# A change to a kernel

A Trainium2 kernel in raw Bass. Each change is traced through the code before it is run; then its result is given, and at the end why.

## The inputs

From the reference program:

~~~python
kernel_name = 'mk_adaln_ffn_d1_seqx_r2_d1fd78'
~~~

The reference program's inputs, by name, type and shape:

~~~text
x: float32 [8, 512, 1024]
cond_2048: float32 [8, 1024]
L0_cond_Wq: float32 [512, 512]
L0_cond_Wk: float32 [512, 512]
L0_cond_Wv: float32 [512, 512]
L0_cond_b: float32 [1]
L0_ffn_weight: int8 [1024, 1024]
L0_ffn_w_scale: float32 [1024, 1]
L0_ffn_bias: float32 [1024]
~~~

## The kernel

This version passes the check below. Parts that the changes do not touch are left out, as marked.

~~~python
from contextlib import ExitStack
import concourse.bass as bass
from concourse import mybir
ALU = mybir.AluOpType
ACT = mybir.ActivationFunctionType
AX_X = mybir.AxisListType.X
F32 = mybir.dt.float32
F32R = mybir.dt.float32r
BF16 = mybir.dt.bfloat16
F16 = mybir.dt.float16
I8 = mybir.dt.int8
I32 = mybir.dt.int32
P = 128
B, C, T = 8, 512, 1024
H, DH = 16, 32
GH = P // DH
G = H // GH
STEPS = B * G
CT = C // P
TT = T // P
N = 512
QH = T // N
NEG = -1e30
LIFT = 2.0 ** 33
EPS = 1e-07
MAGIC = 1.5 * 2.0 ** 23
ROW_BIAS = 3 * DH
ROW_MAX = ROW_BIAS + 2
ROWS = ROW_MAX + 2
# ... lines 30 to 33 left out
RING = 8
PAIRS_OF_TILES = ((0, 1), (2, 3))
FIRST, ADDED = 4, (1, 3, 5, 6)
ADDS = len(ADDED)
FREED = {FIRST: 1, **{tile: k + 1 for k, tile in enumerate(ADDED)}}
READ_BY = {a: i for i, (a, b) in enumerate(PAIRS_OF_TILES)}
SUMMED_BY = {b: i for i, (a, b) in enumerate(PAIRS_OF_TILES)}
LAST_POOLED = 4
OWN = 20
EARLY = (UNITS - OWN) // 2
SUMS_1, TURN_Q, FFN, SUMS_0 = 23, 47, 51, 55
EXTRAS = (SUMS_1, TURN_Q, FFN, SUMS_0)
USES = [use for t in range(1, UNITS, 2) for use in ((("max", t), ("extra", t)) if t in EXTRAS else (("max", t),))]
# ... lines 47 to 52 stand in the diff
def score_bank(t):
    return (t - (t > SUMS_1)) % SCORES
def score_before(t):
    if t == SUMS_1 + 1:
        return t - 1
    return t - 4 if SUMS_1 + 1 < t < SUMS_1 + 1 + SCORES else t - SCORES
def max_of_slot(s, t):
    return (s + 1, (t - OWN) // 2) if t >= OWN else (s, (t + UNITS - OWN) // 2)
def has_max(t, main, ahead):
    return main and (ahead or t < OWN)
def load_q(eng, qk_d, q_stack, s, par, half, k, loaded):
    part = (0, 0, 1)[k]
    rows = qk_d[part][bass.ds(s * P, P), half * N:(half + 1) * N].rearrange("(h r) t -> r h t", h=GH)
    eng.dma_start(q_stack[par][k * DH:(k + 1) * DH, half, :, :].bitcast(F32), rows).then_inc(loaded[par], 16)
def load_k(eng, qk_d, k_stack, s, par, k, loaded):
    part = (2, 3, 2)[k]
    rows = qk_d[part][bass.ds(s * P, P), :].rearrange("(h r) t -> r h t", h=GH)
    eng.dma_start(k_stack[par][k * DH:(k + 1) * DH, :, :].bitcast(F32), rows).then_inc(loaded[par], 16)
def load_bias(eng, bias_d, k_stack, s, par, part, loaded):
# ... lines 72 to 79 stand in the diff
                   k_stack[par][0:ROW_MAX, h, half * N:(half + 1) * N], start=True, stop=True)
    if half == 1:
        mm.then_inc(rowmax_done, 1)
def reduce_max(nc, dve, ring, neg_max, s, pair, rowmax_done, neg_max_done):
    dve.wait_ge(rowmax_done, PAIRS * s + pair + 1)
    nc.vector.tensor_reduce(neg_max[:, pair // CHUNK, pair % CHUNK:pair % CHUNK + 1], ring[:, :],
                            AX_X, ALU.max, negate=True).then_inc(neg_max_done, 1)
def turn_max(pe, buf, neg_max, ident, s, chunk, neg_max_done, maxT_done):
    pe.wait_ge(neg_max_done, PAIRS * s + CHUNK * (chunk + 1))
    pe.transpose(buf[0:CHUNK, 0:P], neg_max[:, chunk, :], ident[:, :]).then_inc(maxT_done, 1)
def high_max(nc, act, buf, max_hi, s, chunk, maxT_done, max_rows, max_hi_done):
    act.wait_ge(maxT_done, 2 * s + chunk + 1)
    wait(act, max_rows[chunk], MAX_ROWS * s)
    nc.scalar.activation(max_hi[:, chunk, :], buf[0:CHUNK, 0:P], ACT.Copy).then_inc(max_hi_done, 1)
def low_max(nc, dve, buf, max_hi, max_lo, s, chunk, max_hi_done, max_lo_done):
    dve.wait_ge(max_hi_done, 2 * s + chunk + 1)
    nc.vector.tensor_tensor(max_lo[:, chunk, :], buf[0:CHUNK, 0:P],
                            max_hi[:, chunk, :].bitcast(F32), ALU.subtract).then_inc(max_lo_done, 1)
def store_max(sp, q_stack, max_hi, max_lo, par, chunk, max_rows):
    for part, rows in ((0, max_hi), (1, max_lo)):
        dst = q_stack[par][ROW_MAX + part:ROW_MAX + part + 1, chunk, :, :]
        sp.dma_start(dst.bitcast(F32), rows[:, chunk, :].bitcast(F32)).then_inc(max_rows[chunk], 16)
# ... lines 102 to 113 stand in the diff
        x_hi = [stack[:, :, :].rearrange("p h t -> p (h t)").rearrange("p (a t) -> p a t", a=CT) for stack in k_stack]
        x_lo = [stack[:, :, :, :].rearrange("p a h n -> p (a h n)").rearrange("p (a t) -> p a t", a=CT) for stack in q_stack]
        mask_rep = sb("mask_rep", [P, 2, T], F32)
        k_scaled = sb("k_scaled", [P, 2, N], F32)
        part_hi = sb("part_hi", [P, 2, T], F32R)
        part_lo = sb("part_lo", [P, 2, T], F32R)
        m8 = sb("m8", [B, T], F32)
        b8 = sb("b8", [B, 1], F32)
        bias8 = sb("bias8", [B, T], F32)
        bias_hi = sb("bias_hi", [B, T], F32R)
        bias_lo = m8[:, :].bitcast(F32R)
        w0_loaded = [sem(f"w0_loaded{a}") for a in range(CT)]
        x0_loaded = [sem(f"x0_loaded{a}") for a in range(CT)]
        w_loaded = sem("w_loaded")
        w_hi_done = sem("w_hi_done")
        w_lo_done = sem("w_lo_done")
        x_loaded = sem("x_loaded")
# ... lines 131 to 144 stand in the diff
        bias_c = sem("bias_c")
        bias_hi_done = sem("bias_hi_done")
# ... lines 147 to 164 stand in the diff
                sp.dma_start(w_raw[:, a, :], weights[0][a * P:(a + 1) * P, :]).then_inc(w0_loaded[a], 16)
                sp.dma_start(x_raw[:, a, :], x[a * P:(a + 1) * P, :]).then_inc(x0_loaded[a], 16)
            def load_w(w):
                sp.wait_ge(w_lo_done, CT + w - 1)
                sp.dma_start(w_raw[:, :, :], weights[w].rearrange("(a p) o -> p a o", p=P)).then_inc(w_loaded, 16)
            def load_x(b, par):
                sp.wait_ge(x_lo_done, CT * b)
                sp.wait_ge(x_hi_done, CT * b)
                sp.dma_start(x_raw[:, :, :], x[bass.ds(b * C, C), :].rearrange("(a p) t -> p a t", p=P)).then_inc(x_loaded, 16)
                wait(sp, k_scaled_done, TT * (b - 1))
                sp.dma_start(mask_rep[:, par, :], mask[bass.ds(b, 1), :].to_broadcast([P, T])).then_inc(mask_loaded[par], 16)
            load_w(1)
            sp.dma_start(mask_rep[:, 0, :], mask[0:1, :].to_broadcast([P, T])).then_inc(mask_loaded[0], 16)
# ... lines 178 to 180 left out
            sp.dma_start(b8[:, :], cond_b.rearrange("(o n) -> o n", o=1).to_broadcast([B, 1])).then_inc(small_loaded, 16)
            def batch(b, par, last=False):
                if not last and not (isinstance(b, int) and b == 0):
                    load_x(b + 1, 1 - par)
                for e in range(STAGES):
                    kind, g = divmod(e, CT)
                    done_hi, done_lo = ((q_hi_done, q_lo_done), (k_hi_done, k_lo_done))[kind]
# ... lines 188 to 190 left out
                    sp.dma_start(qk_d[2 * kind][rows, :], part_hi[:, e % 2, :].bitcast(F32)).then_inc(part_stored[e % 2], 16)
                    sp.dma_start(qk_d[2 * kind + 1][rows, :], part_lo[:, e % 2, :].bitcast(F32)).then_inc(part_stored[e % 2], 16)
                for tt in range(TT):
                    if last and tt == TURN_STORE:
                        sp.wait_ge(max_hi_done, 1)
                        sp.wait_ge(max_lo_done, 1)
                        store_max(sp, q_stack, max_hi, max_lo, 0, 0, max_rows)
                    sp.wait_ge(v_done, TT * b + tt + 1)
                    sp.dma_start(v_d[bass.ds(b * G, G), :, tt, :].rearrange("g p o -> p g o"),
                                 v_out[:, tt % 2, :].rearrange("p (g o) -> p g o", g=G)).then_inc(v_stored[tt % 2], 16)
            batch(0, 0)
            sp.wait_ge(w_lo_done, CT + 2)
            sp.dma_start(w8_words, wT.rearrange("(a p) n -> p a n", p=P)).then_inc(fw_loaded, 16)
            sp.dma_start(ws_rep[:, :], w_scale.rearrange("n o -> o n").to_broadcast([P, T])).then_inc(fw_loaded, 16)
            sp.dma_start(fb_rep[:, :], f_bias.rearrange("(o n) -> o n", o=1).to_broadcast([P, T])).then_inc(fw_loaded, 16)
            sp.wait_ge(bias_hi_done, 1)
            sp.wait_ge(bias_lo_done, 1)
            for g in range(G):
                for part, rows in ((0, bias_hi), (1, bias_lo)):
                    sp.dma_start(bias_d[part].rearrange("(b g) t -> g b t", g=G)[g], rows[:, :].bitcast(F32)).then_inc(bias_stored, 16)
            batch(1, 1)
            with sp.Fori(1, B // 2 - 1) as pair:
                for par in range(2):
                    batch(2 * pair + par, par)
            batch(B - 2, 0)
# ... lines 216 to 233 stand in the diff
                a, term = divmod(k, 3)
                wp, xp = ((w_hi, x_hi), (w_hi, x_lo), (w_lo, x_hi))[term]
                if kind < 2:
                    g, th = divmod(i, 2)
                    lhsT = wp[:, kind, a, g * P:(g + 1) * P]
                    rhs = xp[par][:, a, th * N:(th + 1) * N]
                else:
                    lhsT = xp[par][:, a, i * P:(i + 1) * P]
                    rhs = wp[:, kind, a, :]
                return pe.matmul(bank[:, :], lhsT, rhs, start=(k == 0), stop=(k == 3 * CT - 1))
            def batch(b, par, last=False):
                first = isinstance(b, int) and b == 0
                if first:
                    for a in range(CT):
# ... lines 248 to 251 left out
                        for i in range(TT):
                            for k in range(3 * a, 3 * a + 3):
                                mm = product(par, 0, i, k, banks[i])
                            if a == CT - 1:
                                mm.then_inc(proj_done, 1)
                for n in range(TT if first else 0, GROUPS - TT if last else GROUPS):
                    kind, i = divmod(n, TT)
                    if first and i == 0:
                        pe.wait_ge(w_hi_done, CT + kind)
                        pe.wait_ge(w_lo_done, CT + kind)
                    if n == 0:
                        pe.wait_ge(x_hi_done, CT * (b + 1))
                        pe.wait_ge(x_lo_done, CT * (b + 1))
                    if kind == 0:
                        wait(pe, v_done, TT * (b - 1) + i + 1)
                    elif kind == 1:
                        pe.wait_ge(q_lo_done, TT * b + i + 1)
                    else:
                        pe.wait_ge(k_scaled_done, TT * b + i + 1)
                    for k in range(3 * CT):
# ... lines 272 to 277 stand in the diff
                        if i < len(V_BANKS):
                            pe.wait_ge(k_scaled_done, TT * b + V_BANKS[i] + 1)
                        else:
                            pe.wait_ge(v_done, TT * b + i - len(V_BANKS) + 1)
                        for k in range(3 * CT):
                            mm = product(par, 2, i, k, banks[V_BANKS[i % len(V_BANKS)]])
                            if k == 3 * CT - 1:
                                mm.then_inc(proj_done, 1)
                            if k % 2 == 1:
                                pair, half = divmod(i * 3 * CT // 2 + k // 2, 2)
                                if pair < EARLY:
                                    if (pair, half) == (0, 0):
                                        pe.wait_ge(k_scaled_done, TT * b + 7)
                                    if (pair, half) == (CHUNK, 0):
                                        pe.wait_ge(q2_loaded[0], LOADS_Q)
                                    if half == 0:
                                        wait(pe, neg_max_done, pair - 1)
                                    if (pair, half) == (TURN_AFTER, 0):
                                        pe.wait_ge(k_scaled_done, TT * b + 8)
                                        pe.wait_ge(ident_set, 1)
                                        turn_max(pe, TURN_BANK, neg_max, ident, 0, 0, neg_max_done, maxT_done)
                                    row_max(pe, ring[pair % 2], q_stack, k_stack, 0, pair, half, rowmax_done)
            for b in range(2):
                batch(b, b)
            with pe.Fori(1, B // 2 - 1) as pair:
                for par in range(2):
                    batch(2 * pair + par, par)
            batch(B - 2, 0)
            batch(B - 1, 1, last=True)
        @block.scalar
        def _(act):
            def split_x(b, par):
                act.wait_ge(x_loaded, 16 * b)
                for a in range(CT):
                    if a == 0:
                        wait(act, proj_done, GROUPS * (b - 1))
                    nc.scalar.activation(x_hi[par][:, a, :], x_raw[:, a, :], ACT.Copy).then_inc(x_hi_done, 1)
            for a in range(CT):
                act.wait_ge(w0_loaded[a], 16)
                nc.scalar.activation(w_hi[:, 0, a, :], w_raw[:, a, :], ACT.Copy).then_inc(w_hi_done, 1)
                act.wait_ge(x0_loaded[a], 16)
                nc.scalar.activation(x_hi[0][:, a, :], x_raw[:, a, :], ACT.Copy).then_inc(x_hi_done, 1)
            def split_w(w):
                act.wait_ge(w_loaded, 16 * w)
                nc.scalar.activation(w_hi[:, w, :, :], w_raw[:, :, :], ACT.Copy).then_inc(w_hi_done, 1)
            split_w(1)
            def batch(b, par, last=False):
                for n in range(GROUPS):
# ... lines 326 to 328 left out
                    if kind < 2:
                        slot = (kind * CT + g) % 2
                        if th == 0:
                            wait(act, part_stored[slot], 32 * (b * STAGES // 2 + (kind * CT + g) // 2))
                    if kind == 0:
                        act.wait_ge(proj_done, GROUPS * b + n + 1)
# ... lines 335 to 338 left out
                    else:
                        act.wait_ge(proj_done, GROUPS * b + n + 1)
                        wait(act, v_stored[i % 2], 16 * (b * TT // 2 + i // 2))
                        bank = banks[V_BANKS[i % len(V_BANKS)] if last else i]
                        nc.scalar.activation(v_out[:, i % 2, :], bank[:, :], ACT.Copy).then_inc(v_done, 1)
                        if last and i == TURN_STORE - 1:
                            high_max(nc, act, TURN_BANK, max_hi, 0, 0, maxT_done, max_rows, max_hi_done)
                    if n == TT - 1 and isinstance(b, int) and b == 0:
# ... lines 347 to 353 left out
            with act.Fori(1, B // 2 - 1) as pair:
                for par in range(2):
                    batch(2 * pair + par, par)
            batch(B - 2, 0)
            batch(B - 1, 1, last=True)
        @block.vector
        def _(dve):
            for a in range(CT):
                dve.wait_ge(w_hi_done, a + 1)
                nc.vector.tensor_tensor(w_lo[:, 0, a, :], w_raw[:, a, :], w_hi[:, 0, a, :].bitcast(F32),
# ... lines 364 to 367 left out
            def split_w(w):
                dve.wait_ge(w_hi_done, CT + w)
                nc.vector.tensor_tensor(w_lo[:, w, :, :], w_raw[:, :, :], w_hi[:, w, :, :].bitcast(F32),
                                        ALU.subtract).then_inc(w_lo_done, 1)
            split_w(1)
            def batch(b, par):
# ... lines 374 to 379 left out
                if isinstance(b, int) and b == 0:
                    split_w(2)
                for i in range(TT):
                    th = i % 2
                    if i == 0:
                        dve.wait_ge(mask_loaded[par], 16 * (b // 2 + 1) if isinstance(b, int) else 8 * (b - par) + 16)
                    dve.wait_ge(proj_done, GROUPS * b + TT + i + 1)
                    wait(dve, k_lo_done, TT * b + i - 1)
# ... lines 388 to 399 left out
            nc.vector.tensor_scalar(bias8[:, :], bias8[:, :], 1.0 / LIFT, None, ALU.mult).then_inc(bias_c, 1)
# ... lines 401 to 404 left out
            nc.vector.tensor_copy(fw[:, :, :], w8).then_inc(fw_done, 1)
            batch(1, 1)
            with dve.Fori(1, B // 2) as pair:
                for par in range(2):
                    batch(2 * pair + par, par)
            for pair in range(EARLY):
                reduce_max(nc, dve, ring[pair % 2], neg_max, 0, pair, rowmax_done, neg_max_done)
                if pair == TURN_AFTER:
                    low_max(nc, dve, TURN_BANK, max_hi, max_lo, 0, 0, max_hi_done, max_lo_done)
        @block.gpsimd
        def _(pool):
            nc.gpsimd.memset(ident[:, :], 0.0).then_inc(ident_zeroed, 1)
            pool.wait_ge(ident_zeroed, 1)
            nc.gpsimd.affine_select(out=ident[:, :], in_=ident[:, :], compare_op=ALU.not_equal, fill=1.0, base=0,
                                    pattern=[[-1, P]], channel_multiplier=1).then_inc(ident_set, 1)
            def split_x(b, par):
                for a in range(CT):
                    pool.wait_ge(x_hi_done, CT * b + a + 1)
                    nc.gpsimd.tensor_tensor(x_lo[par][:, a, :], x_raw[:, a, :], x_hi[par][:, a, :].bitcast(F32),
                                            ALU.subtract).then_inc(x_lo_done, 1)
# ... lines 425 to 431 stand in the diff
                    g, th = divmod(i, 2)
                    pool.wait_ge(k_hi_done, TT * b + i + 1)
                    nc.gpsimd.tensor_tensor(part_lo[:, g % 2, th * N:(th + 1) * N], k_scaled[:, i % 2, :],
                                            part_hi[:, g % 2, th * N:(th + 1) * N].bitcast(F32),
                                            ALU.subtract).then_inc(k_lo_done, 1)
            for b in range(2):
                batch(b, b)
            with pool.Fori(1, B // 2 - 1) as pair:
                for par in range(2):
                    batch(2 * pair + par, par)
            batch(B - 2, 0)
            batch(B - 1, 1, last=True)
# ... lines 444 to 454 stand in the diff
        sums_turned = sb("sums_turned", [P, N // DH, DH], F32)
        recips = sb("recips", [P, N // DH], F32)
        factor = sb("factor", [P, 2, N], F32)
        y = sb("y", [P, T], F32)
        q_int = sb("q_int", [P, T], BF16)
        qT = sb("qT", [P, TT, P], BF16)
        absmax = sb("absmax", [P, 2], F32)
        floor = sb("floor", [P, 1], F32)
        scale = sb("scale", [P, 1], F32)
        inv_scale = sb("inv_scale", [P, 1], F32)
        prod = sb("prod", [P, 2, N], F32)
        half16 = sb("half16", [P, 2, N], F16)
        ident16 = sb("ident16", [P, P], BF16)
        ones = sb("ones", [P, DH], F32)
        magic = sb("magic", [P, 2], F32)
        score = banks[0:SCORES]
        pv = banks[7]
        res = v_out[:, :, :].rearrange("p a c -> p (a c)")
# ... lines 473 to 479 stand in the diff
        pv_done = sem("pv_done")
        sum_done = sem("sum_done")
        qT_done = sem("qT_done")
        ffn_done = sem("ffn_done")
        exp_done = sem("exp_done")
        y_raw_done = sem("y_raw_done")
        sums_out = sem("sums_out")
        qT_out = sem("qT_out")
        recip_done = sem("recip_done")
        factor_done = sem("factor_done")
        y_done = sem("y_done")
        absmax_done = sem("absmax_done")
        floor_done = sem("floor_done")
        scale_done = sem("scale_done")
        inv_done = sem("inv_done")
        rounded = sem("rounded")
        q_done = sem("q_done")
        prod_done = sem("prod_done")
        acc_done = sem("acc_done")
        pair_begun = sem("pair_begun")
        pair_done = [sem(f"pair_done{i}") for i in range(len(PAIRS_OF_TILES))]
        half_done = sem("half_done")
        res_done = sem("res_done")
        def halves_before(s, half):
# ... lines 504 to 510 stand in the diff
            body(2, 0)
            with eng.Fori(1, STEPS // 2 - 2) as pair:
                body(2 * pair + 1, 1)
                body(2 * pair + 2, 0)
            body(STEPS - 3, 1)
            body(STEPS - 2, 0)
            body(STEPS - 1, 1, ahead=False)
            body(STEPS, 0, main=False, ahead=False)
        def uses(s, par):
# ... lines 520 to 526 stand in the diff
                    sp.wait_ge(max_lo_done, 2 * s + 2)
                    store_max(sp, q_stack, max_hi, max_lo, par, 1, max_rows)
                if ahead:
                    sp.wait_ge(max_hi_done, 2 * s + 3)
                    sp.wait_ge(max_lo_done, 2 * s + 3)
                    store_max(sp, q_stack, max_hi, max_lo, 1 - par, 0, max_rows)
                if prev:
                    for half in range(2):
# ... lines 535 to 545 stand in the diff
            step(1, 1)
            step(2, 0)
            with sp.Fori(1, STEPS // 2 - 1) as pair:
                step(2 * pair + 1, 1)
                step(2 * pair + 2, 0)
            step(STEPS - 1, 1, ahead=False)
            step(STEPS, 0, main=False, ahead=False)
            sp.wait_ge(out_stored, 32 * STEPS)
        @block.tensor
        def _(pe):
            def taken(s, use):
                kind, t = use
                if not isinstance(s, int):
# ... lines 559 to 562 left out
            def wait_ring(s, use):
                kind, t = use
                if kind == "max":
                    own, pair = max_of_slot(s, t)
                    pe.wait_ge(neg_max_done, PAIRS * own + pair + 1)
                elif t in (SUMS_1, SUMS_0):
                    wait(pe, sums_out, 2 * s + (t == SUMS_0))
                    if not isinstance(s, int) or s + (t == SUMS_0) < STEPS:
                        pe.wait_ge(max_lo_done, 2 * s + (2 if t == SUMS_1 else 3))
# ... lines 572 to 574 left out
                    pe.wait_ge(prod_done, 2 * s)
            def take_ring(s, par, use):
                if isinstance(s, int) and (s < 0 or s == 0 and PLACE[use] < 2):
                    pe.wait_ge(neg_max_done, EARLY)
                else:
                    back, i = s, PLACE[use] - 2
                    while True:
                        if i < 0:
                            back, i = back - 1, i + len(USES)
                        if taken(back, USES[i]):
                            break
                        i -= 2
                    wait_ring(back, USES[i])
# ... lines 588 to 593 stand in the diff
                pe.matmul(score[score_bank(t)][:, :], k_stack[par][0:ROWS, h, kt * P:(kt + 1) * P],
                          q_stack[par][0:ROWS, half, h, :], start=True, stop=True).then_inc(score_done, 1)
            def next_max(s, par, t):
# ... lines 597 to 602 stand in the diff
                    if pair == CHUNK:
                        pe.wait_ge(q2_loaded[stack], LOADS_Q * uses(own, stack))
                    buf = take_ring(s, par, ("max", t + 1))
                else:
                    buf = ring_of(par, ("max", t))
                row_max(pe, buf, q_stack, k_stack, stack, pair, t % 2, rowmax_done)
            def weigh(s, par, kt):
                half = kt // TT
                pe.wait_ge(exp_done, UNITS * s + GH * (kt + 1))
                if kt == 0:
                    pe.wait_ge(v_loaded[par], 16 * uses(s, par))
                if kt % TT == 0:
                    wait(pe, y_raw_done, 2 * s + half)
                for h in range(GH):
                    mm = pe.matmul(pv[h * DH:(h + 1) * DH, :], v_in[:, par, kt % TT, h * DH:(h + 1) * DH],
                                   probs[:, kt % RING, h, :], start=(kt % TT == 0), stop=(kt % TT == TT - 1))
                mm.then_inc(pv_done, 1)
            def sum_rows(s, half, buf):
                if isinstance(s, int) and (s, half) == (0, 0):
                    pe.wait_ge(const_set, 3)
                last = isinstance(s, int) and (s, half) == (STEPS - 1, 1)
                first, adds = (LAST_POOLED, LAST_POOLED - 1) if last else (max(ADDED) + 1, ADDS)
                for tile in range(first, TT):
                    for h in range(GH):
                        pe.matmul(buf[h * DH:(h + 1) * DH, 0:N], ones[:, :], probs[:, tile, h, :], start=(tile == first), stop=False)
                pe.wait_ge(acc_done, ADDS * halves_before(s, half) + adds)
                for h in range(GH):
                    mm = pe.matmul(buf[h * DH:(h + 1) * DH, 0:N], ones[:, :], acc[:, half, h, :], start=(first == TT), stop=True)
                mm.then_inc(sum_done, 1)
# ... lines 632 to 637 stand in the diff
                    tr = pe.transpose(buf16[:, tt * P:(tt + 1) * P], q_int[:, tt * P:(tt + 1) * P], ident16[:, :])
                tr.then_inc(qT_done, 1)
            def ffn(s, buf):
                pe.wait_ge(qT_out, s + 1)
                for half in range(2):
                    cols = slice(half * N, (half + 1) * N)
                    for tt in range(TT):
                        mm = pe.matmul(buf[:, cols], qT[:, tt, :], fw[:, tt, cols], start=(tt == 0), stop=(tt == TT - 1))
                    mm.then_inc(ffn_done, 1)
            def step(s, par, prev=True, main=True, ahead=True):
                for t in range(UNITS):
                    if main:
                        scores(s, par, t)
# ... lines 651 to 657 left out
                    if t == SUMS_1 and (prev or main):
                        buf = take_ring(s, par, use)
                        if main:
                            turn_max(pe, buf[:, N:2 * N], neg_max, ident, s, 1, neg_max_done, maxT_done)
                        if prev:
                            sum_rows(s - 1, 1, buf)
                    if t == SUMS_0 and (main or ahead):
                        buf = take_ring(s, par, use)
                        if ahead:
                            turn_max(pe, buf[:, N:2 * N], neg_max, ident, s + 1, 0, neg_max_done, maxT_done)
# ... lines 668 to 674 left out
        @block.scalar
        def _(act):
# ... lines 677 to 704 left out
            def loads(s, par, t, prev, ahead):
                if s > 0 and ahead and t < 3:
                    if t == 0:
                        wait(act, score_done, UNITS * s)
                    load_k(act, qk_d, k_stack, s + 1, 1 - par, t, k_loaded)
                if s > 0 and ahead and t in (4, 5):
                    load_bias(act, bias_d, k_stack, s + 1, 1 - par, t - 4, k_loaded)
                if ahead and t == 8:
                    if s == 0:
                        for i in range(2):
                            act.wait_ge(v_stored[i], 16 * B * TT // 2)
                    wait(act, pv_done, QH * TT * s)
# ... lines 717 to 724 stand in the diff
                    act.wait_ge(score_done, UNITS * s + UNITS // 2)
                    load_q(act, qk_d, q_stack, s + 2, par, 0, t - 38, q1_loaded)
            def load_res(s):
                wait(act, out_stored, 32 * s)
                act.dma_start(res[:, :], x[bass.ds(s * P, P), :]).then_inc(res_loaded, 16)
            def step(s, par, prev=True, main=True, ahead=True):
                for t in range(UNITS):
                    if main:
                        exps(s, t)
                        loads(s, par, t, prev, ahead)
                    elif t == 0 and prev:
                        load_res(s - 1)
                    if t == 3 and prev:
                        take_y(s - 1, 1)
                    if t == SUMS_1 and main:
                        high_max(nc, act, ring_of(par, ("extra", SUMS_1))[:, N:2 * N], max_hi, s, 1, maxT_done, max_rows, max_hi_done)
                    if t == 35 and main:
                        take_y(s, 0)
                    if t in (37, 39) and prev:
                        round_rows(s - 1, (t - 37) // 2)
                    if t in (41, 43) and prev:
# ... lines 746 to 755 stand in the diff
            def recip(s, half, buf):
                dve.wait_ge(sum_done, 2 * s + half + 1)
                wait(dve, recip_done, 2 * s + half)
                nc.vector.transpose(sums_turned[:, :, :].rearrange("p b c -> p (b c)"), buf[:, 0:N]).then_inc(sums_out, 1)
                dve.wait_ge(sums_out, 2 * s + half + 1)
                wait(dve, factor_done, 2 * s + half)
                nc.vector.reciprocal(recips[:, :], sums_turned[:, :, 0]).then_inc(recip_done, 1)
            def spread(s, half):
                dve.wait_ge(recip_done, 2 * s + half + 1)
                wait(dve, y_done, 2 * (s - 1) + half + 1)
                nc.vector.transpose(factor[:, half, :].rearrange("p (b c) -> p b c", c=DH),
                                    recips[:, :].rearrange("p (b o) -> p b o", o=1).to_broadcast([P, N // DH, DH])).then_inc(factor_done, 1)
# ... lines 768 to 790 left out
            def step(s, par, prev=True, main=True, ahead=True):
                for t in range(UNITS):
                    if t % 2 == 1 and has_max(t, main, ahead):
                        own, pair = max_of_slot(s, t)
                        reduce_max(nc, dve, ring_of(par, ("max", t)), neg_max, own, pair, rowmax_done, neg_max_done)
                    if t == SUMS_1 and main:
                        low_max(nc, dve, ring_of(par, ("extra", SUMS_1))[:, N:2 * N], max_hi, max_lo, s, 1, max_hi_done, max_lo_done)
# ... lines 798 to 806 left out
                        scales(s - 1)
                    if t == TURN_Q and prev:
                        take_qT(s - 1, ring_of(par, ("extra", TURN_Q)))
                    if t == FFN and prev:
                        for half in range(2):
                            scale_product(s - 1, half, ring_of(par, ("extra", FFN)))
                    if t == SUMS_0 and ahead:
                        low_max(nc, dve, ring_of(par, ("extra", SUMS_0))[:, N:2 * N], max_hi, max_lo, s + 1, 0, max_hi_done, max_lo_done)
                    if t == SUMS_0 and main:
                        recip(s, 0, ring_of(par, ("extra", SUMS_0)))
                    if t == SUMS_0 + 4 and main:
                        spread(s, 0)
# ... lines 819 to 825 stand in the diff
                                    pattern=[[-1, P]], channel_multiplier=1).then_inc(ident16_set, 1)
            def begin_pair(s, half, i):
                a, b = PAIRS_OF_TILES[i]
                pool.wait_ge(pv_done, QH * TT * s + half * TT + b + 1)
                pool.sem_inc(pair_begun, 1)
                pool.dma_start(probs[:, b, :, :], probs[:, a, :, :], accum_op=ALU.add).then_inc(pair_done[i], 16)
            def add(s, half, k):
                tile = ADDED[k]
                if tile in SUMMED_BY:
                    pool.wait_ge(pair_done[SUMMED_BY[tile]], 16 * (halves_before(s, half) + 1))
                if k == 0:
                    pool.wait_ge(exp_done, UNITS * s + GH * (half * TT + FIRST + 1))
# ... lines 838 to 896 left out
def program(nc, x, mask, wqT, wkT, wvT, cond_b, wT, w_scale, f_bias, out):
    x = x.rearrange("b c t -> (b c) t")
    out = out.rearrange("b c t -> (b c) t")
    qk_d = [nc.dram_tensor(f"qk_part{i}", [B * C, T], F32, kind="Internal").ap() for i in range(4)]
    v_d = nc.dram_tensor("v_steps", [STEPS, P, TT, P], F32, kind="Internal").ap()
    bias_d = [nc.dram_tensor(f"bias_part{i}", [STEPS, T], F32, kind="Internal").ap() for i in range(2)]
    with ExitStack() as ctx:
        fw = ctx.enter_context(nc.sbuf_tensor("fw", [P, TT, T], BF16))
        ws_rep = ctx.enter_context(nc.sbuf_tensor("ws_rep", [P, T], F32))
        fb_rep = ctx.enter_context(nc.sbuf_tensor("fb_rep", [P, T], F32))
        q_stack = [ctx.enter_context(nc.sbuf_tensor(f"q_stack{i}", [P, QH, GH, N], F32R)) for i in range(2)]
        k_stack = [ctx.enter_context(nc.sbuf_tensor(f"k_stack{i}", [P, GH, T], F32R)) for i in range(2)]
        neg_max = ctx.enter_context(nc.sbuf_tensor("neg_max", [P, 2, CHUNK], F32))
        max_hi = ctx.enter_context(nc.sbuf_tensor("max_hi", [CHUNK, 2, P], F32R))
# ... lines 911 to 929 stand in the diff
    import numpy as np
    import concourse.bacc as bacc
    from concourse.bass_utils import run_bass_kernel_spmd
    nc = bacc.Bacc("TRN2", target_bir_lowering=False, num_devices=1)
    laid_out = {
        "x": x, "mask": cond_2048,
        "wqT": np.asarray(L0_cond_Wq).T, "wkT": np.asarray(L0_cond_Wk).T, "wvT": np.asarray(L0_cond_Wv).T,
        "cond_b": L0_cond_b, "wT": np.ascontiguousarray(np.asarray(L0_ffn_weight).T).view(np.int32),
        "w_scale": L0_ffn_w_scale, "f_bias": L0_ffn_bias,
    }
    arrays, aps = {}, []
    for name, a in laid_out.items():
# ... lines 942 to 944 left out
    aps.append(nc.dram_tensor("out", (B, C, T), F32, kind="ExternalOutput").ap())
# ... lines 946 to 948 left out
~~~

## The check

Each version is built for the chip and then run in the instruction-level simulator with its race detector on. The run must end, and the outputs must be finite and agree with the reference within bounds. A version can fail by a data race, a semaphore race, a deadlock, NaN or inf, wrong values, a read of memory that it has not written, or a refusal by the build. The simulator fills memory that was never written with NaN and refuses most reads of bytes that still belong to an earlier tile. The race detector takes semaphore waits and drains, with what follows from them, as order. Queue order serves between TensorE's matmuls and transposes, except in the row-tile case below; on another engine it does not order a compute instruction's write after an earlier compute instruction's read, whatever the distance. It also counts as data races, when nothing orders them, two engines on one PSUM bank and 32-partition quadrant, reads included; two matmuls from different row tiles of one tiling mode into one bank and quadrant; and two Pool instructions in which different Q7 cores both read or both write the same 16 partitions, the cores being counted from each operand's start partition. A wait on an engine's compute instruction covers its earlier compute instructions. Most reads of SBUF or PSUM bytes last written under another tensor's name are refused, padding included.

## Change 1, to the kernel above

~~~diff
--- before.py
+++ after.py
@@ -47,6 +47,9 @@
 PLACE = {use: i for i, use in enumerate(USES)}
 SCORES = 3
 MAX_ROWS = 16 * 2
+GROUPS = 3 * TT
+STAGES = 2 * CT
+PROJECTED = GROUPS * B
 def wait(eng, sem, value):
     if not isinstance(value, int) or value > 0:
         eng.wait_ge(sem, value)
@@ -72,8 +75,8 @@
     row = bias_d[part][bass.ds(s, 1), :].rearrange("o (h t) -> o h t", h=1).to_broadcast([1, GH, T])
     eng.dma_start(k_stack[par][ROW_BIAS + part:ROW_BIAS + part + 1, :, :].bitcast(F32), row).then_inc(loaded[par], 16)
 def set_rows(nc, q_stack, k_stack, stack_set):
-    nc.gpsimd.memset(q_stack[:, :, :, :].bitcast(F32), LIFT).then_inc(stack_set, 1)
-    nc.gpsimd.memset(k_stack[:, :, :].bitcast(F32), 1.0).then_inc(stack_set, 1)
+    nc.gpsimd.memset(k_stack[ROW_BIAS:ROWS, :, :].bitcast(F32), 1.0).then_inc(stack_set, 1)
+    nc.gpsimd.memset(q_stack[ROW_BIAS:ROWS, :, :, :].bitcast(F32), LIFT).then_inc(stack_set, 1)
 def row_max(pe, ring, q_stack, k_stack, par, pair, half, rowmax_done):
     chunk, h, qt = pair // CHUNK, pair // GH % GH, pair % GH
     mm = pe.matmul(ring[:, half * N:(half + 1) * N], q_stack[par][0:ROW_MAX, chunk, h, qt * P:(qt + 1) * P],
@@ -102,12 +105,13 @@
 def project(nc, x, mask, wqT, wkT, wvT, qk_d, v_d, bias_d, cond_b, fw, wT, ws_rep, fb_rep, w_scale, f_bias,
             banks, ring, q_stack, k_stack, neg_max, max_hi, max_lo, ident, v_out, v_stored,
             stack_set, k_loaded, q1_loaded, q2_loaded, rowmax_done, neg_max_done,
-            ident_set, maxT_done, max_hi_done, max_lo_done, max_rows):
+            ident_set, maxT_done, max_hi_done, max_lo_done, max_rows,
+            block, sems, v_in, v_loaded, proj_done, part_stored, v_done, fw_done):
     QHI, QLO, KHI, KLO = range(4)
     with ExitStack() as ctx:
         sb = lambda name, shape, dt: ctx.enter_context(nc.sbuf_tensor(name, shape, dt))
-        sem = lambda name: ctx.enter_context(nc.semaphore(name))
-        w_raw = sb("w_raw", [P, CT, C], F32)
+        sem = lambda name: sems.enter_context(nc.semaphore(name))
+        w_raw = v_in[:, :, :, :].rearrange("p i a c -> p (i a c)").rearrange("p (a c) -> p a c", a=CT)
         w_hi = sb("w_hi", [P, 3, CT, C], F32R)
         w_lo = sb("w_lo", [P, 3, CT, C], F32R)
         x_raw = sb("x_raw", [P, CT, T], F32)
@@ -131,14 +135,11 @@
         mask_loaded = [sem(f"mask_loaded{i}") for i in range(2)]
         x_hi_done = sem("x_hi_done")
         x_lo_done = sem("x_lo_done")
-        proj_done = sem("proj_done")
         q_hi_done = sem("q_hi_done")
         q_lo_done = sem("q_lo_done")
         k_scaled_done = sem("k_scaled_done")
         k_hi_done = sem("k_hi_done")
         k_lo_done = sem("k_lo_done")
-        v_done = sem("v_done")
-        part_stored = [sem(f"part_stored{i}") for i in range(2)]
         small_loaded = sem("small_loaded")
         bias_a = sem("bias_a")
         bias_b = sem("bias_b")
@@ -147,18 +148,14 @@
         bias_lo_done = sem("bias_lo_done")
         bias_stored = sem("bias_stored")
         fw_loaded = sem("fw_loaded")
-        fw_done = sem("fw_done")
         ident_zeroed = sem("ident_zeroed")
         w8 = w_raw[:, :, :].rearrange("p a b -> p (a b)").bitcast(I8).rearrange("p (a b) -> p a b", a=TT)
         w8_words = w_raw[:, :, :].rearrange("p a b -> p (a b)").bitcast(I32).rearrange("p (a b) -> p a b", a=TT)
         weights = [wqT, wkT, wvT]
-        GROUPS = 3 * TT
-        V_BANKS = (0, 1, 2)
+        V_BANKS = tuple((bank + SCORES - TT) % SCORES for bank in range(SCORES))
         TURN_BANK = banks[7]
         TURN_AFTER = CHUNK + 2
         TURN_STORE = TURN_AFTER * 4 // (3 * CT)
-        STAGES = 2 * CT
-        block = ctx.enter_context(nc.Block())
         @block.sync
         def _(sp):
             for a in range(CT):
@@ -216,18 +213,21 @@
             sp.wait_ge(bias_stored, 16 * 2 * G)
             for i in range(2):
                 sp.wait_ge(part_stored[i], 32 * (B - 1) * STAGES // 2)
-            sp.wait_ge(stack_set, 2)
+            sp.wait_ge(proj_done, GROUPS * (B - 1))
             for k in range(3):
                 load_q(sp, qk_d, q_stack, 0, 0, 0, k, q1_loaded)
             for k in range(3):
                 load_k(sp, qk_d, k_stack, 0, 0, k, k_loaded)
+            sp.wait_ge(stack_set, 1)
             for part in range(2):
                 load_bias(sp, bias_d, k_stack, 0, 0, part, k_loaded)
             for k in range(3):
                 load_q(sp, qk_d, q_stack, 0, 0, 1, k, q2_loaded)
+            sp.wait_ge(fw_done, 1)
+            for i in range(2):
+                sp.wait_ge(v_stored[i], 16 * (B - 1) * TT // 2)
+            sp.dma_start(v_in[:, 0, :, :], v_d[0]).then_inc(v_loaded[0], 16)
             batch(B - 1, 1, last=True)
-            for i in range(2):
-                sp.wait_ge(part_stored[i], 32 * B * STAGES // 2)
         @block.tensor
         def _(pe):
             def product(par, kind, i, k, bank):
@@ -272,6 +272,7 @@
                         mm = product(par, kind, i, k, banks[i])
                     mm.then_inc(proj_done, 1)
                 if last:
+                    pe.wait_ge(stack_set, 2)
                     pe.wait_ge(k_loaded[0], LOADS_K)
                     pe.wait_ge(q1_loaded[0], LOADS_Q)
                     for i in range(TT):
@@ -425,7 +426,9 @@
             def batch(b, par, last=False):
                 if last:
                     pool.wait_ge(proj_done, GROUPS * b)
+                    pool.wait_ge(k_lo_done, TT * b)
                     set_rows(nc, q_stack[0], k_stack[0], stack_set)
+                    pool.wait_ge(stack_set, 2)
                 else:
                     split_x(b + 1, 1 - par)
                 for i in range(TT):
@@ -444,11 +447,11 @@
 def attend(nc, x, qk_d, v_d, bias_d, fw, ws_rep, fb_rep, out,
            banks, ring, q_stack, k_stack, neg_max, max_hi, max_lo, ident, v_out, v_stored,
            stack_set, k_loaded, q1_loaded, q2_loaded, rowmax_done, neg_max_done,
-           ident_set, maxT_done, max_hi_done, max_lo_done, max_rows):
+           ident_set, maxT_done, max_hi_done, max_lo_done, max_rows,
+           block, sems, v_in, v_loaded, proj_done, part_stored, v_done, fw_done):
     with ExitStack() as ctx:
         sb = lambda name, shape, dt: ctx.enter_context(nc.sbuf_tensor(name, shape, dt))
-        sem = lambda name: ctx.enter_context(nc.semaphore(name))
-        v_in = sb("v_in", [P, 2, TT, P], F32)
+        sem = lambda name: sems.enter_context(nc.semaphore(name))
         probs = sb("probs", [P, RING, GH, N], F32)
         acc = sb("acc", [P, QH, GH, N], F32)
         y_raw = sb("y_raw", [P, 2, N], F32)
@@ -473,7 +476,6 @@
         const_set = sem("const_set")
         ident16_set = sem("ident16_set")
         zeroed = sem("zeroed")
-        v_loaded = [sem(f"v_loaded{i}") for i in range(2)]
         res_loaded = sem("res_loaded")
         out_stored = sem("out_stored")
         score_done = sem("score_done")
@@ -504,7 +506,6 @@
             return QH * s + half
         def ring_of(par, use):
             return ring[(len(USES) * par + PLACE[use]) % 2]
-        block = ctx.enter_context(nc.Block())
         def all_steps(eng, body):
             body(0, 0, prev=False)
             body(1, 1)
@@ -520,7 +521,6 @@
             return (s - par) // 2 + 1
         @block.sync
         def _(sp):
-            sp.dma_start(v_in[:, 0, :, :], v_d[0]).then_inc(v_loaded[0], 16)
             def step(s, par, prev=True, main=True, ahead=True):
                 if main:
                     sp.wait_ge(max_hi_done, 2 * s + 2)
@@ -535,11 +535,12 @@
                         sp.wait_ge(res_done, 2 * (s - 1) + half + 1)
                         sp.dma_start(out[bass.ds((s - 1) * P, P), half * N:(half + 1) * N],
                                      res[:, half * N:(half + 1) * N]).then_inc(out_stored, 16)
-            sp.wait_ge(stack_set, 4)
+            sp.wait_ge(proj_done, PROJECTED)
             for k in range(3):
                 load_q(sp, qk_d, q_stack, 1, 1, 0, k, q1_loaded)
             for k in range(3):
                 load_k(sp, qk_d, k_stack, 1, 1, k, k_loaded)
+            sp.wait_ge(stack_set, 3)
             for part in range(2):
                 load_bias(sp, bias_d, k_stack, 1, 1, part, k_loaded)
             step(0, 0, prev=False)
@@ -588,6 +589,8 @@
                 return ring_of(par, use)
             def scores(s, par, t):
                 half, kt, h = t // (TT * GH), t // GH % TT, t % GH
+                if isinstance(s, int) and s == 0 and t < SCORES:
+                    pe.wait_ge(v_done, B * TT - SCORES + 1 + t)
                 if t % (UNITS // 2) == 0:
                     pe.wait_ge(max_rows[half], MAX_ROWS * (s + 1))
                 wait(pe, exp_done, UNITS * s + score_before(t) + 1)
@@ -597,6 +600,8 @@
                 own, pair = max_of_slot(s, t)
                 stack = 1 - par if t >= OWN else par
                 if t % 2 == 0:
+                    if isinstance(own, int) and (own, pair) == (1, 0):
+                        pe.wait_ge(stack_set, 4)
                     if pair == 0:
                         pe.wait_ge(k_loaded[stack], LOADS_K * uses(own, stack))
                         pe.wait_ge(q1_loaded[stack], LOADS_Q * uses(own, stack))
@@ -632,6 +637,7 @@
             def turn_q(s, buf):
                 if isinstance(s, int) and s == 0:
                     pe.wait_ge(ident16_set, 1)
+                    pe.wait_ge(fw_done, 1)
                 pe.wait_ge(q_done, 2 * s + 2)
                 buf16 = buf[:, :].bitcast(BF16)
                 for tt in range(TT):
@@ -717,8 +723,6 @@
                     act.dma_start(v_in[:, 1 - par, :, :], v_d[bass.ds(s + 1, 1)].rearrange("o p a c -> (o p) a c")).then_inc(v_loaded[1 - par], 16)
                 if prev and t == 30:
                     load_res(s - 1)
-                if s == 0 and t == 24:
-                    act.wait_ge(stack_set, 4)
                 if ahead and t in (24, 25, 26):
                     load_q(act, qk_d, q_stack, s + 1, 1 - par, 1, t - 24, q2_loaded)
                 if ahead and t in (38, 39, 40) and not (isinstance(s, int) and s + 2 >= STEPS):
@@ -746,10 +750,15 @@
                         make_ints(s - 1, (t - 41) // 2)
                     if t == SUMS_0 and ahead:
                         high_max(nc, act, ring_of(par, ("extra", SUMS_0))[:, N:2 * N], max_hi, s + 1, 0, maxT_done, max_rows, max_hi_done)
+            for i in range(2):
+                act.wait_ge(part_stored[i], 16 * B * STAGES)
             for s in range(STEPS + 1):
                 step(s, s % 2, prev=s > 0, main=0 <= s < STEPS, ahead=s < STEPS - 1)
         @block.vector
         def _(dve):
+            dve.wait_ge(proj_done, PROJECTED)
+            for i in range(2):
+                dve.wait_ge(part_stored[i], 16 * B * STAGES)
             nc.vector.memset(ones[:, :], 1.0).then_inc(const_set, 1)
             nc.vector.memset(magic[:, 0:1], MAGIC).then_inc(const_set, 1)
             nc.vector.memset(magic[:, 1:2], -MAGIC).then_inc(const_set, 1)
@@ -819,7 +828,11 @@
             all_steps(dve, step)
         @block.gpsimd
         def _(pool):
+            pool.wait_ge(proj_done, PROJECTED)
+            for i in range(2):
+                pool.wait_ge(part_stored[i], 16 * B * STAGES)
             set_rows(nc, q_stack[1], k_stack[1], stack_set)
+            pool.wait_ge(stack_set, 4)
             nc.gpsimd.memset(ident16[:, :], 0.0).then_inc(zeroed, 1)
             pool.wait_ge(zeroed, 1)
             nc.gpsimd.affine_select(out=ident16[:, :], in_=ident16[:, :], compare_op=ALU.not_equal, fill=1.0, base=0,
@@ -911,19 +924,24 @@
         max_lo = ctx.enter_context(nc.sbuf_tensor("max_lo", [CHUNK, 2, P], F32R))
         ident = ctx.enter_context(nc.sbuf_tensor("ident", [P, P], F32))
         v_out = ctx.enter_context(nc.sbuf_tensor("v_out", [P, 2, C], F32))
+        v_in = ctx.enter_context(nc.sbuf_tensor("v_in", [P, 2, TT, P], F32))
         score = [ctx.enter_context(nc.psum_tensor(f"score{i}", [P, N], F32)) for i in range(SCORES)]
         ring = [ctx.enter_context(nc.psum_tensor(f"ring{i}", [P, 2 * N], F32)) for i in range(2)]
         pv = ctx.enter_context(nc.psum_tensor("pv", [P, N], F32))
         banks = score + [buf[:, half * N:(half + 1) * N] for buf in ring for half in range(2)] + [pv]
-        stack_set, rowmax_done, neg_max_done, ident_set, maxT_done, max_hi_done, max_lo_done = (
+        stack_set, rowmax_done, neg_max_done, ident_set, maxT_done, max_hi_done, max_lo_done, proj_done, v_done, fw_done = (
             ctx.enter_context(nc.semaphore(name)) for name in
-            ("stack_set", "rowmax_done", "neg_max_done", "ident_set", "maxT_done", "max_hi_done", "max_lo_done"))
-        k_loaded, q1_loaded, q2_loaded, max_rows, v_stored = (
+            ("stack_set", "rowmax_done", "neg_max_done", "ident_set", "maxT_done", "max_hi_done", "max_lo_done",
+             "proj_done", "v_done", "fw_done"))
+        k_loaded, q1_loaded, q2_loaded, max_rows, v_stored, v_loaded, part_stored = (
             [ctx.enter_context(nc.semaphore(f"{name}{i}")) for i in range(2)]
-            for name in ("k_loaded", "q1_loaded", "q2_loaded", "max_rows", "v_stored"))
+            for name in ("k_loaded", "q1_loaded", "q2_loaded", "max_rows", "v_stored", "v_loaded", "part_stored"))
+        sems = ctx.enter_context(ExitStack())
+        block = ctx.enter_context(nc.Block())
         shared = (banks, ring, q_stack, k_stack, neg_max, max_hi, max_lo, ident, v_out, v_stored,
                   stack_set, k_loaded, q1_loaded, q2_loaded, rowmax_done, neg_max_done,
-                  ident_set, maxT_done, max_hi_done, max_lo_done, max_rows)
+                  ident_set, maxT_done, max_hi_done, max_lo_done, max_rows,
+                  block, sems, v_in, v_loaded, proj_done, part_stored, v_done, fw_done)
         project(nc, x, mask, wqT, wkT, wvT, qk_d, v_d, bias_d, cond_b, fw, wT, ws_rep, fb_rep, w_scale, f_bias, *shared)
         attend(nc, x, qk_d, v_d, bias_d, fw, ws_rep, fb_rep, out, *shared)
 def kernel(x, cond_2048, L0_cond_Wq, L0_cond_Wk, L0_cond_Wv, L0_cond_b, L0_ffn_weight, L0_ffn_w_scale, L0_ffn_bias):
~~~

### Trace

1. The diff, in order:
- `GROUPS`, `STAGES` become global; `PROJECTED` = 192.
- `set_rows`: partitions 96..99 only, k before q.
- `project` signature; its semaphores come from `sems`; `w_raw` becomes a view of `v_in`.
- `proj_done`, `v_done`, `part_stored`, `fw_done` move out; `V_BANKS` is rotated; `project`'s block goes.
- SP: waits on `proj_done`, `stack_set` 1, `fw_done`, `v_stored`, then the `v_in` load; the final `part_stored` waits go.
- PE: `stack_set` 2. Pool: `k_lo_done` before `set_rows`, `stack_set` 2 after.
- `attend`: shared block and semaphores, and new waits on SP, PE, ACT, DVE and Pool; ACT's `stack_set` 4 goes.
- `program`: allocates `v_in`, the shared semaphores, `sems` and one block.

2. Operands of `set_rows`. `ROW_BIAS` = 96, `ROW_MAX` = 98, `ROWS` = 100. Are all rows read by the matmuls written? Loads fill rows 0..95 of both stacks. In k, rows 96 and 97 take the bias and 98 and 99 keep 1.0. In q, rows 96 and 97 keep LIFT and 98 and 99 come from `store_max`. `scores` reads 0:100 and `row_max` reads 0:98. Every row has a writer under its own tensor name. Pool writes SBUF through an fp32 view, which is legal.

3. Stack 0 while batch 7 runs. `q_stack[0]` and `k_stack[0]` are x_lo[0] and x_hi[0], last read by batch 6. SP waits `proj_done` 168, after all of batch 6's matmuls; PE itself waited on the splits. `load_q` and `load_k` touch partitions 0..95, the memsets 96..99, so they are disjoint. `load_bias` overwrites k rows 96 and 97 after `stack_set` 1, which is the k memset because k now comes first. PE waits `stack_set` 2 before reading. `store_max` into rows 98 and 99 waits for `max_hi_done`, which follows a PE transpose issued after that wait.

4. Q7 cores. The Trainium skill's GPSIMD page says consecutive Pool instructions are no barrier between cores. A memset starting at partition 96 is counted from its start, so its cores differ from those of a 128-partition instruction. Before it, `k_lo_done` 56 covers all earlier Pool work (the split of batch 7's x came before batch 6's k_lo work). After it, `stack_set` 2 is waited. The two memsets have the same start and count, so the cores match. In `attend`, the stores behind `part_stored` 1024 were issued after SP saw all k_lo work (SP's use of `done_lo` is in left-out lines, but the stored data needs it), and `stack_set` 4 follows. This holds.

5. V banks. (0+3-8)%3 = 1, then 2, then 0, so V_BANKS = (1,2,0). Last batch: i=5 goes to bank 0, i=6 to bank 1, i=7 to bank 2. Score t=0,1,2 waits `v_done` 64-3+1+t = 62, 63, 64, that is i=5, 6, 7, each the last user of bank t. For i=0 the wait is `k_scaled_done` 56+1+1, bank 1's K group. For i=3 the wait is `v_done` 57, the read of i=0 from the same bank. ACT reads with the same tuple. There is no shared bank without order.

6. Bank 7. It was TURN_BANK; `weigh` writes it as `pv`. Does DVE's `low_max` read end first? PE's t=0 score waits `max_rows[0]` 32; those DMAs were issued after SP waited `max_lo_done` 1. It closes. The ring's first use in `attend` waits `neg_max_done` 22 = EARLY.

7. `w_raw` on `v_in`. 2*8*128 = 2048 fp32 words equals 4*512, so the view fits and 8 KiB moves rather than grows. SP loads slot 0 after `fw_done` 1, which follows every split of weights and the int8 copy. Data source: `v_d[0]` is batch 0; `v_stored` 16*7*4 = 448 per slot is all stores issued before batch 7. ACT loads slot 1 at t=8 after `v_stored` 512, whose last stores SP issued after its own `fw_done` wait. PE waits `v_loaded[0]` 16. Bytes are written under `v_in` in both phases.

8. Freed SBUF reused by `attend`. `project`'s stack exits and w_hi, w_lo, x_raw, part_hi, part_lo, k_scaled, mask_rep and the bias tiles are reallocated, with no barrier. Can `probs` or `ones` be written over a live reader? `part_stored` per slot: 4 stages a batch, 32 each, 8 batches = 1024 = 16*8*8. DVE and Pool wait both slots and `proj_done` 192. ACT waits both slots and, for its last V copy, already waited `proj_done` 56+... corrected: `GROUPS * b + n + 1` = 168+24 = 192. PE's reads of weights and x are covered; PE's own x waits cover the readers of x_raw. SP waited `bias_stored` before batch 7, so its later stores carry the bias tiles. mask_rep and k_scaled end with the k splits, behind the part stores.

9. Stack 1. SP waits `proj_done` 192, loads rows 0..95, then waits `stack_set` 3 (k memset) before bias. PE waits `stack_set` 4 at (own, pair) = (1, 0), reached at s=0, t=20, where `max_of_slot` gives (1, 0). ACT's removed wait at t=24 guarded a full-height memset; the memset now reaches only rows 96..99 while `load_q` writes 0..95. x_lo[1] readers ended with ACT's `proj_done` 192. DRAM rows of later steps are behind ACT's `part_stored`.

10. `neg_max` and `max_hi` across the phases. Step 1's pair 0 overwrites chunk 0 after DVE waited `max_hi_done` 1, hence after the transpose read it. `res` on `v_out` is loaded from s=1 on, after `v_stored` 512 on ACT.

11. `fw`. DVE writes it; PE now waits `fw_done` in the s=0 `turn_q`, before any `ffn`. The waits for `ws_rep` and `fb_rep` are in left-out DVE lines ahead of the copy; they cannot be read here.

12. Cycles. SP's batch 7 prelude needs batch 6's matmuls, stores already issued, `stack_set` 1 and `fw_done` 1. Pool's `set_rows` needs `proj_done` 168 and `k_lo_done` 56, both from batch 6. The `attend` waits need batch 7's stores, which SP issues before entering `attend`. No cycle forms. `stack_set` rises only from Pool in one chain, so each wait has one meeting increment.

13. Build. Two functions per engine in one block are traced one after the other; the printed lines do not show whether the builder objects. `sems` is entered before `block`, so semaphores outlive it and cannot be reused.

14. Forecast: a pass. The riskiest new access is the first `attend` write into freed SBUF, closed by `part_stored` 1024 with `proj_done` 192. What remains uncertain is left-out waits and double registration on the block.

Verdict before the run: it passes the check (chance of passing: 77 in 100).

### Result

The version passed the check. It also gave the right result on a Trainium2 chip.

## Why change 1 passed

A near version failed with a data race:

~~~text
RaceCondition: Serialization hazard (Pool instruction with Q7 core 6 writing SBUF partitions 96-111 then Pool instruction with Q7 core 0 writing SBUF partitions 96-111): the earlier instruction is Pool instruction #91 and engine Pool is only synchronized with Pool instructions through #89 when the current instruction issues; two Q7 cores both reading, or both writing, the same 16 SBUF partitions at the same time can corrupt data and hang the Pool engine (seen on trn2 hardware). Make the Pool engine wait for the earlier instruction's completion before it issues the current one.
Earlier instruction:
[cut]
~~~

From that version to this one:

~~~diff
--- before.py
+++ after.py
@@ -427,5 +427,7 @@
                 if last:
                     pool.wait_ge(proj_done, GROUPS * b)
+                    pool.wait_ge(k_lo_done, TT * b)
                     set_rows(nc, q_stack[0], k_stack[0], stack_set)
+                    pool.wait_ge(stack_set, 2)
                 else:
                     split_x(b + 1, 1 - par)
@@ -831,4 +833,5 @@
                 pool.wait_ge(part_stored[i], 16 * B * STAGES)
             set_rows(nc, q_stack[1], k_stack[1], stack_set)
+            pool.wait_ge(stack_set, 4)
             nc.gpsimd.memset(ident16[:, :], 0.0).then_inc(zeroed, 1)
             pool.wait_ge(zeroed, 1)
~~~

The riskiest spot is Pool's order around `set_rows`. Its memsets now start at partition 96, so core 0 writes 96..99. In a 128-partition instruction core 6 writes 96..111. Queue order does not hold the cores apart.

In the last batch `pool.wait_ge(k_lo_done, TT * b)`, with the value 56, waits for batch 6's last `part_lo` subtract. `proj_done` 168 does not cover it. DVE's `wait(dve, k_lo_done, TT * b + i - 1)` lets K group i=7 run once the subtract i=5 is done, so the last two subtracts can be open.

The near version lacks that wait. Its message has core 6 and then core 0 writing 96-111, with #91 open and Pool synchronized only through #89. That gap fits the last subtract, i=7, before the k memset. The cut message does not name the pair, but core 0 comes second, so the later instruction is a memset that starts at partition 96. Of the three added waits only `k_lo_done` stands between a 128-partition instruction and a following `set_rows`, so it is the one that removes this fault.

`pool.wait_ge(stack_set, 2)` and `pool.wait_ge(stack_set, 4)` guard the opposite direction, from the memsets to the next 128-partition instruction. The effect of omitting only those was not run. The deciding rule is in the check and the message: two Q7 cores may not both write the same 16 partitions unordered. The GPSIMD page adds that consecutive Pool instructions are no barrier.

The trace in hindsight. The forecast was right. Step 4 decided it: cores counted from start partition 96, `k_lo_done` 56 before `set_rows`, and `stack_set` 2 and 4 after it. The near version's message confirms that the first wait is needed. 

Steps 4 and 8 rest partly on SP's left-out `done_hi`, `done_lo` waits behind the part stores. Step 11 rests on left-out DVE lines before the `fw` copy. Step 13 left open whether the builder takes two functions per engine in one block. The passing run settles that doubt, and shows no race in the simulator at the left-out places.

To carry over. When a Pool instruction's start partition changes, recount which Q7 core serves each group of 16 partitions, and check for a completion wait against the Pool instructions before and after it; a wait on another engine's progress may leave the last ones open.
